# A change to a kernel

A Trainium2 kernel in raw Bass. Each change is traced through the code before it is run; then its result is given, and at the end why.

## The inputs

From the reference program:

~~~python
kernel_name = 'mk_prb_d1_jaxref_r8_51bd08'
~~~

The reference program's inputs, by name, type and shape:

~~~text
L0_attn_x: float32 [16, 256, 128]
L0_attn_W_q: float32 [128, 128]
L0_attn_W_k: float32 [128, 128]
L0_attn_W_v: float32 [128, 128]
L0_attn_W_o: float32 [128, 128]
L0_attn_gn_weight: float32 [128]
L0_attn_gn_bias: float32 [128]
L0_ffn_norm_w: float32 [128]
L0_ffn_w_macro: float32 [4, 128]
L0_ffn_w_micro: float32 [4, 2, 128]
L0_ffn_w1: float32 [8, 256, 128]
L0_ffn_w2: float32 [8, 128, 256]
~~~

## The kernel

This version passes the check below. Parts that the changes do not touch are left out, as marked.

~~~python
from contextlib import ExitStack
import concourse.bass as bass
from concourse import mybir
F32 = mybir.dt.float32
F32R = mybir.dt.float32r
ALU = mybir.AluOpType
ACT = mybir.ActivationFunctionType
AX_X = mybir.AxisListType.X
P = 128
B, T, D = 16, 256, 128
H = 16
DH = D // H
GH = 4
G = H // GH
TB = T // P
ITEM = 512
TI = ITEM // P
NI = B * T // ITEM
SLOTS = 2 * NI
E = 8
NG, PG = 4, 2
F = 256
FC = F // P
K = E * FC
LAG = 3
RING = 4
NR = NG + E
# ... lines 28 to 35 stand in the diff
                  ("qdecay", GH * T), ("kdecay", T), ("kdecay_tok", P), ("qdecay_plain", P),
                  ("headmask", P), ("causal", P), ("headmean", P)):
    CONST[_name] = (_at, _at + _w)
# ... lines 39 to 46 stand in the diff
GN_OPS = 10
def constants():
    import numpy as np
    c = np.zeros((P, NCONST), np.float32)
    def put(name, a):
        lo, hi = CONST[name]
        c[:, lo:hi] = np.asarray(a, np.float64).reshape(a.shape[0], -1)
# ... lines 54 to 56 left out
    t = np.arange(T)[None, :]
# ... lines 58 to 62 left out
    put("kdecay_tok", (g ** -np.arange(P)[None, :]).T)
# ... lines 64 to 67 left out
    put("qdecay_plain", q[:, P:T])
    put("earlier", np.tile((np.arange(NG)[:, None] > np.arange(NG)[None, :]).astype(float)[None], (P, 1, 1)))
    put("wins_needed", np.tile(np.arange(NG)[None] - 1.0, (P, 1)))
    put("minus_half", np.full((P, 8), -0.5))
# ... lines 72 to 77 stand in the diff
    eng.wait_ge(sem, value)
def program(nc, x, w_q, w_k, w_v, w_o, gn_weight, gn_bias, norm_w, w_macro, w_micro, w1, w2, const, out):
    z_dram = nc.dram_tensor("z_rounds", (2 * NI * ITEM, D), F32, kind="Internal").ap()
    xa_dram = nc.dram_tensor("x_plus_attn", (B * T, D), F32, kind="Internal").ap()
    c_dram = nc.dram_tensor("combine", (SLOTS * E * TI, P), F32, kind="Internal").ap()
    x_rows = x.rearrange("b t d -> (b t) d")
    out_rows = out.rearrange("b t d -> (b t) d")
    def item_rows(rows, i):
        return rows[bass.ds(i * ITEM, ITEM), :].rearrange("(t p) d -> p t d", p=P)
    def batch_rows(rows, b):
        return rows[bass.ds(b * T, T), :].rearrange("(t p) d -> p t d", p=P)
    with ExitStack() as ctx:
        def sb(name, shape, dt=F32):
            return ctx.enter_context(nc.sbuf_tensor(name, shape, dt))
        def bank(name):
            return ctx.enter_context(nc.psum_tensor(name, [P, 512], F32))
        def sem(name):
            return ctx.enter_context(nc.semaphore(name))
        cst = sb("cst", [P, NCONST])
        def const_of(name):
            return cst[:, CONST[name][0]:CONST[name][1]]
        ident = const_of("ident")
        vecs = sb("vecs", [P, 3])
# ... lines 101 to 106 stand in the diff
        w1hi = sb("w1hi", [P, K, P], F32R)
# ... lines 108 to 121 stand in the diff
        rstd = sb("rstd", [P, TI])
        zhi = sb("zhi", [P, 2, ITEM], F32R)
        zlo = sb("zlo", [P, 2, ITEM], F32R)
        lgT = sb("lgT", [P, ITEM])
        logit = sb("logit", [P, TI, NR])
        rt = sb("rt", [P, 24, TI * NG])
        beats = sb("beats", [P, 3, TI, NG, NG])
        combine = sb("combine_tok", [P, NG, PG, TI])
        combine_T = sb("combine_T", [E * TI, P])
        cbc = sb("cbc", [P, 2, E, ITEM])
        hf = sb("hf", [P, RING, ITEM])
# ... lines 133 to 139 left out
        xt = sb("xt", [P, TB, D])
# ... lines 141 to 155 left out
        ynT = sb("ynT", [P, T])
        xa_out = sb("xa_out", [P, TB, D])
        up = [bank(f"up{n}") for n in range(2)]
        down = [bank(f"down{n}") for n in range(2)]
        m0, m1, pp, yy = bank("m0"), bank("m1"), bank("pp"), bank("yy")
        wbank = up + down
# ... lines 162 to 172 stand in the diff
        s_base = sem("s_base")
# ... lines 174 to 179 stand in the diff
        s_whi = sem("s_whi")
        s_wlo = sem("s_wlo")
        s_ln = sem("s_ln")
        s_ln_step = sem("s_ln_step")
        s_ln_var = sem("s_ln_var")
        s_ln_pow = sem("s_ln_pow")
# ... lines 186 to 225 left out
        s_gn_ms = sem("s_gn_ms")
        s_gn_pow = sem("s_gn_pow")
        s_yn = sem("s_yn")
# ... lines 229 to 237 stand in the diff
                slot(it * 2 + 1, 1, second=True)
                slot(it * 2 + 2, 0, second=True)
            for i in range(SLOTS - 1 - 2 * pairs_alone, SLOTS - 1):
                slot(i, i % 2, second=True)
            slot(SLOTS - 1, 1, second=True, last=True)
# ... lines 243 to 278 stand in the diff
                    sp.wait_ge(s_xa_stored, (i - NI) * 32 + 32)
                    sp.dma_start(xa_in[:], item_rows(xa_dram, i - NI)).then_inc(s_xa_in, 16)
            def finish_store(i, second):
                if second:
                    sp.wait_ge(s_fin_out, at(i - NI, 1, 1))
                else:
                    sp.wait_ge(s_fin_sum, at(i, 1, 1))
                dst = item_rows(out_rows, i - NI) if second else item_rows(z_dram, i + NI)
                sp.dma_start(dst, res[:]).then_inc(s_z_stored, 16)
# ... lines 288 to 294 stand in the diff
                    sp.wait_ge(s_xT, at(i, 1, 1))
                    if first:
                        sp.wait_ge(s_z_stored, 16)
                    sp.dma_start(xt[:], batch_rows(z_dram, i + 1)).then_inc(s_xt, 16)
# ... lines 299 to 318 stand in the diff
        def _(pe):
            pe.wait_ge(s_const0, 16)
            def weights(n):
# ... lines 322 to 340 stand in the diff
                pe.wait_ge(s_zn, at(j, 1, 1))
                wait(pe, s_cT_sb, at(j, 1, 0))
                for t in range(TI):
                    mm = pe.transpose(pp[:, t * P:(t + 1) * P], zn[:, t, :], ident)
                mm.then_inc(s_zT, 1)
            def prep_logits(j, par):
                pe.wait_ge(s_zlo, at(j, 1, 1))
                pe.matmul(pp[:, :], rhi[:], zhi[:, par, :], start=True, stop=False)
                pe.matmul(pp[:, :], rlo[:], zhi[:, par, :], start=False, stop=False)
                pe.matmul(pp[:, :], rhi[:], zlo[:, par, :], start=False, stop=True).then_inc(s_lgT, 1)
            def prep_logits_back(j):
                pe.wait_ge(s_lgT_sb, at(j, 1, 1))
                for t in range(TI):
                    mm = pe.transpose(pp[:, t * P:(t + 1) * P], lgT[:, t * P:(t + 1) * P], ident)
                mm.then_inc(s_logit, 1)
            def prep_combine(j):
                pe.wait_ge(s_router, at(j, ROUTER_OPS, ROUTER_OPS))
                pe.transpose(pp[0:E * TI, 0:P], combine[:].rearrange("p g k t -> p (g k t)"), ident)\
                    .then_inc(s_cT, 1)
            def expert_up(i, par, k):
                if k == 0:
                    pe.wait_ge(s_zlo, at(i, 1, 1))
                wait(pe, s_hhi, at(i, K, k - 1))
# ... lines 364 to 366 left out
                pe.matmul(o, w1hi[:, k, :], zlo[:, par, :], start=False, stop=True).then_inc(s_up, 1)
            def expert_down(i, k):
                e, first = k // FC, k % FC == 0
                pe.wait_ge(s_hlo, at(i, K, k + 1))
                if first:
                    wait(pe, s_prod, at(i, E, e - 1))
# ... lines 373 to 375 left out
                pe.matmul(o, w2hi[:, k, :], hlo[:, k % RING, :], start=False, stop=not first)\
                    .then_inc(s_down, 1)
            def finish(i, par):
                pe.wait_ge(s_acc, at(i, E - 1, E - 1))
                pe.wait_ge(s_logit_sb, min(i + 3, SLOTS) if isinstance(i, int) else at(i, 1, 3))
                for t in range(TI):
                    mm = pe.transpose(pp[:, t * P:(t + 1) * P], acc[:, par, t * P:(t + 1) * P], ident)
                mm.then_inc(s_fin, 1)
            def ret_transpose(i):
                if isinstance(i, int) and i == 0:
                    pe.wait_ge(s_ln, 1)
# ... lines 387 to 393 stand in the diff
            def ret_qk(i):
                pe.wait_ge(s_xT_sb, at(i, 1, 1))
                pe.matmul(m1[:, 0:T], wT[:, 0, :], xT[:], start=True, stop=True)
                pe.matmul(m1[:, T:2 * T], wT[:, 1, :], xT[:], start=True, stop=True).then_inc(s_qk, 1)
            def ret_vk(i):
                for t in range(TB):
                    mm = pe.matmul(m0[:, t * T:(t + 1) * T], xT[:, t * P:(t + 1) * P],
                                   wT[:, 1:3, :].rearrange("p a n -> p (a n)"), start=True, stop=True)
                mm.then_inc(s_vk, 1)
# ... lines 403 to 407 left out
            def ret_score(i, t, g):
# ... lines 409 to 414 left out
                rows = slice(32 * g, 32 * g + 32)
                pe.matmul(o[:, :], kT[rows, t * P:(t + 1) * P], qblk[rows, :, t * P:(t + 1) * P],
                          start=True, stop=True, tile_position=(32 * g, 0)).then_inc(s_score, 1)
            def ret_av(i, t):
                pe.wait_ge(s_A, at(i, TB * G, (t + 1) * G))
                o = yy[:, t * P:(t + 1) * P]
                if t == 0:
                    wait(pe, s_wo_sb, at(i, 1, 0))
                else:
                    pe.matmul(o, state[:], q1[:], start=True, stop=False, skip_group_check=True)
                for h in range(GH):
                    for g in range(G):
                        mm = pe.matmul(yy[32 * g:32 * g + 32, t * P:(t + 1) * P],
# ... lines 428 to 430 left out
                mm.then_inc(s_av, 1)
            def ret_head_mean(i):
                pe.wait_ge(s_gn, at(i, GN_OPS, 6))
                pe.matmul(yy[:, T:T + 2], const_of("headmean"), ghm[:], start=True, stop=True)\
                    .then_inc(s_gn_ps, 1)
            def ret_out(i):
                pe.wait_ge(s_yn, at(i, 1, 1))
                for t in range(TB):
# ... lines 439 to 460 stand in the diff
                        expert_down(i, k - LAG)
                    elif not first:
                        expert_down(i - 1, k - LAG + K)
                    if k == 0:
                        ret_transpose(i)
                    if k == 1:
                        ret_qk(i)
                    if k == 2:
                        ret_vk(i)
                    if k == 1 and not first:
                        ret_head_mean(i - 1)
                    if k == 4:
# ... lines 473 to 478 stand in the diff
                        if k == 5:
                            prep_logits(i + 1, 1 - par)
                        if k == 6:
                            prep_logits_back(i + 1)
                    if k == 9 and not first:
                        finish(i - 1, 1 - par)
                    if 5 <= k < 5 + TB * G:
                        ret_score(i, (k - 5) // G, (k - 5) % G)
                    if k == 10:
                        ret_av(i, 0)
                    if k == 14:
                        ret_av(i, 1)
                    if k == 13 and not last:
                        if not first:
                            pe.wait_ge(s_fin_sum, at(i, 1, 0))
                        prep_combine(i + 1)
            slots_of(pe, slot)
            for k in range(K - LAG, K):
                expert_down(SLOTS - 1, k)
            ret_head_mean(B - 1)
            ret_out(B - 1)
# ... lines 500 to 523 stand in the diff
                act.wait_ge(s_zT, at(j, 1, 1))
                wait(act, s_up, at(j, K, -K))
                act.activation(zhi[:, par, :], pp[:, :], ACT.Copy, scale=norm_col).then_inc(s_zhi, 1)
# ... lines 527 to 529 left out
            def router_tanh(j):
                act.wait_ge(s_router, at(j, ROUTER_OPS, 5))
                act.activation(rt[:, 6, :], rt[:, 5, :], ACT.Tanh, scale=0.5).then_inc(s_tanh, 1)
                act.activation(rt[:, 7, :], rt[:, 3, :], ACT.Abs).then_inc(s_tanh, 1)
                act.wait_ge(s_tanh, at(j, 3, 2))
                act.activation(rt[:, 8, :], rt[:, 7, :], ACT.Tanh, scale=0.5).then_inc(s_tanh, 1)
            def prep_combine(j):
                act.wait_ge(s_cT, at(j, 1, 1))
                wait(act, s_c_stored, at(j, 16, 0))
                act.activation(combine_T[:], pp[0:E * TI, 0:P], ACT.Copy).then_inc(s_cT_sb, 1)
            def hidden(i, k):
                act.wait_ge(s_up, at(i, K, k + 1))
                wait(act, s_hlo, at(i, K, k + 1 - RING))
                act.activation(hf[:, k % RING, :], up[k % 2][:, :], ACT.Silu).then_inc(s_hf, 1)
                wait(act, s_down, at(i, K, k + 1 - RING))
                act.activation(hhi[:, k % RING, :], up[k % 2][:, :], ACT.Silu).then_inc(s_hhi, 1)
            def ret_xT(i):
                act.wait_ge(s_xT, at(i, 1, 1))
                wait(act, s_vk, at(i, 1, 0))
                act.activation(xT[:], m0[:, 0:T], ACT.Copy).then_inc(s_xT_sb, 1)
            def ret_v(i):
                act.wait_ge(s_vk, at(i, 1, 1))
                wait(act, s_av, at(i, TB, 0))
                for t in range(TB):
                    src = m0[:, t * T + P:(t + 1) * T].rearrange("p (g h d) -> p g h d", g=G, h=GH)
                    flat = vpad[:, t].rearrange("p g h a d -> p g (h a) d")[:, :, ::GH + 1, :]
                    act.activation(flat, src, ACT.Copy).then_inc(s_v_sb, 1)
                act.activation(v0[:], m0[:, P:T], ACT.Copy).then_inc(s_v_sb, 1)
            def ret_norm(i):
                act.wait_ge(s_gn, at(i, GN_OPS, GN_OPS))
# ... lines 560 to 580 stand in the diff
                        ret_xT(i)
                    if k == 2:
# ... lines 583 to 588 stand in the diff
                        if k == 5:
                            prep_logits(i + 1)
                        if k == 8:
                            router_tanh(i + 1)
                        if k == 13:
                            prep_combine(i + 1)
            slots_of(act, slot)
# ... lines 596 to 635 stand in the diff
            dve.memset(rlo[:].bitcast(F32), 0.0).then_inc(s_zero, 1)
            dve.memset(vpad[:].rearrange("p t g h a d -> p (t g h a d)"), 0.0).then_inc(s_zero, 1)
            def prep_mean_square(j):
# ... lines 639 to 641 left out
                dve.tensor_scalar(ms[:, 1, :], ms[:, 0, :], 1.0 / D, RMS_EPS, ALU.mult, ALU.add)\
                    .then_inc(s_ms, 1)
            def prep_low(j, par):
                dve.wait_ge(s_zhi, at(j, 1, 1))
                dve.scalar_tensor_tensor(out=zlo[:, par, :], in0=pp[:, :], scalar=norm_col,
# ... lines 647 to 658 left out
            def router(j, part):
                m = logit[:, :, 0:NG]
                u = logit[:, :, NG:NR].rearrange("p t (g k) -> p t g k", k=PG)
                def need(n):
                    dve.wait_ge(s_router, at(j, ROUTER_OPS, n))
                if part == 0:
# ... lines 665 to 674 left out
                    dve.tensor_tensor(row(5), m, wide(one(0)), ALU.subtract).then_inc(s_router, 1)
# ... lines 676 to 678 left out
                    dve.tensor_tensor(beats[:, 1], beats[:, 0], early, ALU.mult).then_inc(s_router, 1)
                if part == 1:
                    need(6)
                    dve.tensor_tensor(beats[:, 2], beats[:, 1], beats[:, 1].rearrange("p t i j -> p t j i"),
                                      ALU.subtract).then_inc(s_router, 1)
# ... lines 684 to 704 left out
                if part == 3:
                    need(14)
                    dve.tensor_tensor(row(16), row(15), row(10), ALU.mult).then_inc(s_router, 1)
# ... lines 708 to 710 left out
                    dve.tensor_tensor(row(21), row(16), row(12), ALU.mult).then_inc(s_router, 1)
                    need(17)
                    dve.scalar_tensor_tensor(out=one(19), in0=one(17), scalar=TOPK_EPS, in1=one(18),
                                             op0=ALU.mult, op1=ALU.add).then_inc(s_router, 1)
                if part == 4:
                    need(19)
                    dve.tensor_tensor(row(20), row(14), wide(one(19)), ALU.mult).then_inc(s_router, 1)
# ... lines 718 to 720 left out
                    dve.tensor_tensor(row(23), row(21), row(22), ALU.mult).then_inc(s_router, 1)
                    need(22)
                    wait(dve, s_cT, at(j, 1, 0))
                    picked = combine[:].rearrange("p g k t -> p k t g")
                    dve.tensor_tensor(picked[:, 0], row(23), row(4), ALU.mult).then_inc(s_router, 1)
                    need(23)
                    dve.tensor_tensor(picked[:, 1], row(23), picked[:, 0], ALU.subtract)\
                        .then_inc(s_router, 1)
            def low(i, k):
                dve.wait_ge(s_hhi, at(i, K, k + 1))
                wait(dve, s_down, at(i, K, k + 1 - RING))
                dve.tensor_tensor(hlo[:, k % RING, :], hf[:, k % RING, :],
# ... lines 733 to 740 stand in the diff
                    dst = prod[:, e % 2, :]
                dve.tensor_tensor(dst, down[e % 2][:, :], cbc[:, par, e, :], ALU.mult).then_inc(s_prod, 1)
# ... lines 743 to 749 stand in the diff
                if second:
                    dve.wait_ge(s_fin_sum, at(i, 1, 1))
                    dve.wait_ge(s_xa_in, at(i - NI, 16, 16))
                    dve.tensor_tensor(flat, flat, xa_in[:].rearrange("p t d -> p (t d)"), ALU.add)\
                        .then_inc(s_fin_out, 1)
            def ret_qk(i):
                dve.wait_ge(s_qk, at(i, 1, 1))
                wait(dve, s_av, at(i, TB, 0))
                dve.tensor_tensor(qblk[:], m1[:, 0:T].unsqueeze(1).broadcast_to([P, GH, T]),
                                  const_of("qdecay").rearrange("p (h t) -> p h t", h=GH), ALU.mult)\
                    .then_inc(s_qk_sb, 1)
                dve.tensor_tensor(q1[:], m1[:, P:T], const_of("qdecay_plain"), ALU.mult).then_inc(s_qk_sb, 1)
                dve.tensor_tensor(kT[:], m1[:, T:2 * T], const_of("kdecay"), ALU.mult).then_inc(s_qk_sb, 1)
            def ret_k0(i):
                dve.wait_ge(s_v_sb, at(i, V_COPIES, V_COPIES))
                dve.tensor_tensor(k0[:], m0[:, 0:P], const_of("kdecay_tok"), ALU.mult).then_inc(s_k0, 1)
# ... lines 766 to 769 left out
            def ret_mask(i, n):
                dve.wait_ge(s_score, at(i, TB * G, n + 1))
                t, g = n // G, n % G
                src = (m0, m1)[g % 2][:, :].rearrange("p (h q) -> p h q", h=GH)
                dve.tensor_tensor(A[:, t, g], src, const_of("causal").unsqueeze(1).broadcast_to([P, GH, P]),
                                  ALU.mult).then_inc(s_A, 1)
            def ret_stats(i):
                dve.wait_ge(s_av, at(i, TB, TB))
                dve.bn_stats(gst[:], yy[:, 0:T]).then_inc(s_gn, 1)
                dve.wait_ge(s_gn, at(i, GN_OPS, 1))
                me, ve, mo, vo = gst[:, 1:2], gst[:, 2:3], gst[:, 4:5], gst[:, 5:6]
                dve.tensor_scalar(ghm[:, 0:1], me, mo, 0.5, ALU.add, ALU.mult).then_inc(s_gn, 1)
                dve.tensor_tensor(gsq[:, 0:1], me, me, ALU.mult).then_inc(s_gn, 1)
                dve.tensor_scalar(gsq[:, 1:2], ve, vo, 1.0 / T, ALU.add, ALU.mult).then_inc(s_gn, 1)
                dve.wait_ge(s_gn, at(i, GN_OPS, 3))
                dve.scalar_tensor_tensor(out=gsq[:, 2:3], in0=mo, scalar=mo, in1=gsq[:, 0:1],
                                         op0=ALU.mult, op1=ALU.add).then_inc(s_gn, 1)
                dve.wait_ge(s_gn, at(i, GN_OPS, 5))
                dve.scalar_tensor_tensor(out=ghm[:, 1:2], in0=gsq[:, 2:3], scalar=0.5, in1=gsq[:, 1:2],
                                         op0=ALU.mult, op1=ALU.add).then_inc(s_gn, 1)
            def ret_var(i):
                dve.wait_ge(s_gn_ps, at(i, 1, 1))
                dve.tensor_copy(gmv[:], yy[:, T:T + 2]).then_inc(s_gn_mean, 1)
                dve.wait_ge(s_gn_mean, at(i, 1, 1))
                dve.tensor_tensor(gv[:, 0:1], gmv[:, 0:1], gmv[:, 0:1], ALU.mult).then_inc(s_gn, 1)
                dve.wait_ge(s_gn, at(i, GN_OPS, 7))
                dve.scalar_tensor_tensor(out=gv[:, 1:2], in0=gmv[:, 1:2], scalar=LN_EPS, in1=gv[:, 0:1],
                                         op0=ALU.add, op1=ALU.subtract).then_inc(s_gn, 1)
            def ret_affine(i):
                dve.wait_ge(s_gn_pow, at(i, 1, 1))
                dve.tensor_tensor(gv[:, 2:3], gst[:, 0:1], gnw_col, ALU.mult).then_inc(s_gn, 1)
                dve.wait_ge(s_gn, at(i, GN_OPS, 9))
                dve.tensor_tensor(gst[:, 1:2], gmv[:, 0:1], gv[:, 2:3], ALU.mult).then_inc(s_gn_ms, 1)
                dve.wait_ge(s_gn_ms, at(i, 1, 1))
                dve.tensor_tensor(gv[:, 3:4], gnb_col, gst[:, 1:2], ALU.subtract).then_inc(s_gn, 1)
            def ret_residual(i):
                dve.wait_ge(s_wo, at(i, 1, 1))
                dve.wait_ge(s_xres, at(i, 16, 16))
# ... lines 808 to 835 stand in the diff
                        if k >= 4:
                            weigh(i, par, (k - 4) // 2)
                        elif not first:
                            weigh(i - 1, 1 - par, E - 2 + k // 2)
                    if k == 0 and not last:
                        prep_mean_square(i + 1)
                    if k == 1:
                        ret_qk(i)
                    if k == 2 and not first:
                        ret_var(i - 1)
                    if k == 4 and not first:
                        ret_affine(i - 1)
                    if k == 2:
                        ret_k0(i)
                    if k == 4:
                        ret_state(i)
                    if k == 3 and not last:
                        prep_low(i + 1, 1 - par)
                    if k == 7 and not first:
                        ret_residual(i - 1)
                    if 5 <= k < 5 + TB * G:
                        ret_mask(i, k - 5)
                    if not last:
                        if k == 6:
                            prep_logits(i + 1)
                        if 7 <= k < 12:
# ... lines 862 to 869 stand in the diff
            ret_affine(B - 1)
            weigh(SLOTS - 1, 1, E - 2)
            weigh(SLOTS - 1, 1, E - 1)
            ret_residual(B - 1)
            finish(SLOTS - 1, True)
        @block.gpsimd
        def _(pool):
# ... lines 877 to 888 stand in the diff
                else:
                    pool.wait_ge(s_zt, at(j - 2, 16, 16))
                wait(pool, s_zT, at(j, 1, 0))
                pool.tensor_tensor(zn[:], source(j)[:], source(j)[:], ALU.mult).then_inc(s_sq, 1)
            def prep_norm(j):
                pool.wait_ge(s_ms, at(j, 2, 2))
                pool.tensor_tensor(rstd[:], ms[:, 1, :], half[:, 0:TI], ALU.pow).then_inc(s_rstd, 1)
                pool.wait_ge(s_rstd, at(j, 1, 1))
                pool.tensor_tensor(zn[:], source(j)[:], rstd[:].unsqueeze(2).broadcast_to([P, TI, D]), ALU.mult)\
                    .then_inc(s_zn, 1)
            def add(i, par, e):
                pool.wait_ge(s_prod, at(i, E, e + 1))
                if e > 1:
                    pool.wait_ge(s_acc, at(i, E - 1, e - 1))
                pool.tensor_tensor(acc[:, par, :], acc[:, par, :], prod[:, e % 2, :], ALU.add)\
                    .then_inc(s_acc, 1)
# ... lines 905 to 916 stand in the diff
                    add(i - 1, 1 - par, E - 2)
                if not last:
                    prep_norm(i + 1)
                if not first:
                    group_norm(i - 1)
# ... lines 922 to 929 stand in the diff
            add(SLOTS - 1, 1, E - 2)
            add(SLOTS - 1, 1, E - 1)
_INS = ["L0_attn_x", "L0_attn_W_q", "L0_attn_W_k", "L0_attn_W_v", "L0_attn_W_o", "L0_attn_gn_weight",
# ... lines 933 to 950 left out
~~~

## The check

Each version is built for the chip and then run in the instruction-level simulator with its race detector on. The run must end, and the outputs must be finite and agree with the reference within bounds. A version can fail by a data race, a semaphore race, a deadlock, NaN or inf, wrong values, a read of memory that it has not written, or a refusal by the build. The simulator fills memory that was never written with NaN and refuses most reads of bytes that still belong to an earlier tile. The race detector takes semaphore waits and drains, with what follows from them, as order. Queue order serves between TensorE's matmuls and transposes, except in the row-tile case below; on another engine it does not order a compute instruction's write after an earlier compute instruction's read, whatever the distance. It also counts as data races, when nothing orders them, two engines on one PSUM bank and 32-partition quadrant, reads included; two matmuls from different row tiles of one tiling mode into one bank and quadrant; and two Pool instructions in which different Q7 cores both read or both write the same 16 partitions, the cores being counted from each operand's start partition. A wait on an engine's compute instruction covers its earlier compute instructions. Most reads of SBUF or PSUM bytes last written under another tensor's name are refused, padding included.

## Change 1, to the kernel above

~~~diff
--- before.py
+++ after.py
@@ -28,8 +28,7 @@
 LN_EPS = 1e-5
 RMS_EPS = 1e-6
 TOPK_EPS = 1e-9
-LNC = NI
-LNT = B * T // P // LNC
+LNBUF = 4
 CONST = {}
 _at = 0
 for _name, _w in (("ident", P), ("earlier", NG * NG), ("wins_needed", NG), ("minus_half", 8),
@@ -39,8 +38,10 @@
     _at += _w
 NCONST = _at
 NFIRST = CONST["qdecay"][0]
+WPROJ = 1 + K // 4
 WGROUPS = 2 + 2 * K // 4
-LN_BEFORE = 3
+LN_OPS = TI + 6
+CBC_PARTS = 4
 ROUTER_OPS = 24
 V_COPIES = 3
 QK_OPS = 3
@@ -72,6 +73,8 @@
     return c
 def at(i, per_slot, nth):
     return i * per_slot + nth
+def block_of(n):
+    return (n - 1 if n < WPROJ else n - WPROJ - 1) * 4
 def wait(eng, sem, value):
     if isinstance(value, int) and value <= 0:
         return
@@ -101,6 +104,7 @@
         norm_col, gnw_col, gnb_col = (vecs[:, n:n + 1] for n in range(3))
         wnat = sb("wnat", [P, 4, D])
         rnat = sb("rnat", [NR, D])
+        spare = sb("spare", [P, 1])
         wT = sb("wT", [P, 4, D])
         rhi = sb("rhi", [P, P], F32R)
         rlo = sb("rlo", [P, P], F32R)
@@ -108,14 +112,14 @@
         w1lo = sb("w1lo", [P, K, P], F32R)
         w2hi = sb("w2hi", [P, K, P], F32R)
         w2lo = sb("w2lo", [P, K, P], F32R)
-        xall = sb("xall", [P, LNC, LNT, D])
+        xln = sb("xln", [P, LNBUF, TI, D])
         w1nat = sb("w1nat", [P, K, D])
         w2nat_sb = sb("w2nat", [P, E, F])
         w2nat = w2nat_sb[:]
         def w2nat_block(c):
             return w2nat_sb[:, c // FC, (c % FC) * P:(c % FC + 1) * P]
-        stats = sb("stats", [P, LNC, LNT, 6])
-        ln = sb("ln", [P, LNC, 6, LNT])
+        stats = sb("stats", [P, TI, 6])
+        ln = sb("ln", [P, 6, TI])
         zt = sb("zt", [P, TI, D])
         zn = sb("zn", [P, TI, D])
         ms = sb("ms", [P, 2, TI])
@@ -162,11 +166,12 @@
         s_const0 = sem("s_const0")
         s_const = sem("s_const")
         s_vecs = sem("s_vecs")
+        s_vecs2 = sem("s_vecs2")
         s_wnat = sem("s_wnat")
         s_rnat = sem("s_rnat")
         s_w1nat = sem("s_w1nat")
         s_w2nat = sem("s_w2nat")
-        s_xall = [sem(f"s_xall{n}") for n in range(LNC)]
+        s_xln = sem("s_xln")
         s_zt = sem("s_zt")
         s_xt = sem("s_xt")
         s_xres = sem("s_xres")
@@ -174,6 +179,7 @@
         s_xa_in = sem("s_xa_in")
         s_cbc = sem("s_cbc")
         s_z_stored = sem("s_z_stored")
+        s_piece_stored = sem("s_piece_stored")
         s_xa_stored = sem("s_xa_stored")
         s_c_stored = sem("s_c_stored")
         s_wtp = sem("s_wtp")
@@ -229,9 +235,14 @@
         s_wo = sem("s_wo")
         s_wo_sb = sem("s_wo_sb")
         s_zero = sem("s_zero")
+        def buf_of(c, par):
+            return xln[:, c] if isinstance(c, int) else xln[:, 1 - par]
         def slots_of(eng, slot, pairs_alone=0):
             slot(0, 0, first=True)
-            with eng.Fori(0, NI // 2) as it:
+            with eng.Fori(0, NI // 4) as it:
+                slot(it * 2 + 1, 1, norm=True)
+                slot(it * 2 + 2, 0, norm=True)
+            with eng.Fori(NI // 4, NI // 2) as it:
                 slot(it * 2 + 1, 1)
                 slot(it * 2 + 2, 0)
             with eng.Fori(NI // 2, NI - 1 - pairs_alone) as it:
@@ -243,36 +254,41 @@
         block = ctx.enter_context(nc.Block())
         @block.sync
         def _(sp):
-            x_pieces = x_rows.rearrange("(c t p) d -> c p t d", c=LNC, p=P)
-            z_pieces = z_dram[0:B * T, :].rearrange("(c t p) d -> c p t d", c=LNC, p=P)
-            sp.dma_start(xall[:, 0], x_pieces[0]).then_inc(s_xall[0], 16)
+            def load_piece(c, par):
+                sp.dma_start(buf_of(c, par), item_rows(x_rows, c)).then_inc(s_xln, 16)
+            def store_piece(c, par):
+                sp.wait_ge(s_ln, at(c, 1, 1))
+                stored = s_z_stored if isinstance(c, int) and c == 0 else s_piece_stored
+                sp.dma_start(item_rows(z_dram, c), buf_of(c, par)).then_inc(stored, 16)
+            load_piece(0, 0)
             sp.dma_start(cst[:, 0:NFIRST], const[:, 0:NFIRST]).then_inc(s_const0, 16)
             for n, w in enumerate((w_q, w_k, w_v, w_o)):
                 sp.dma_start(wnat[:, n, :], w).then_inc(s_wnat, 16)
-            sp.dma_start(xall[:, 1], x_pieces[1]).then_inc(s_xall[1], 16)
+            sp.wait_ge(s_xln, 16)
+            load_piece(1, 0)
             sp.dma_start(cst[:, NFIRST:], const[:, NFIRST:]).then_inc(s_const, 16)
-            for n in range(2, LNC):
-                sp.dma_start(xall[:, n], x_pieces[n]).then_inc(s_xall[n], 16)
+            for c in (2, 3):
+                sp.wait_ge(s_xln, at(c, 16, 0))
+                load_piece(c, 0)
             sp.dma_start(xres[:], batch_rows(x_rows, 0)).then_inc(s_xres, 16)
-            def store_piece(n):
-                sp.wait_ge(s_ln, n + 1)
-                sp.dma_start(z_pieces[n], xall[:, n]).then_inc(s_z_stored, 16)
-            store_piece(0)
-            def load_item(j, stored):
+            store_piece(0, 0)
+            def load_item(j):
                 sp.wait_ge(s_zn, at(j, 1, 0))
-                sp.wait_ge(s_z_stored, stored * 16)
                 sp.dma_start(zt[:], item_rows(z_dram, j)).then_inc(s_zt, 16)
-            def spread(j, par, prods):
+            def spread(j, par, prods, parts=1):
                 sp.wait_ge(s_cT_sb, at(j, 1, 1))
                 rows = c_dram[bass.ds(j * (E * TI), E * TI), :]
                 sp.dma_start(rows, combine_T[:]).then_inc(s_c_stored, 16)
                 wait(sp, s_prod, prods)
                 sp.wait_ge(s_c_stored, at(j, 16, 16))
-                flat = rows.rearrange("(o r) p -> o (r p)", o=1).broadcast_to([P, E * ITEM])
-                sp.dma_start(cbc[:, par].rearrange("p e t -> p (e t)"), flat).then_inc(s_cbc, 16)
-            spread(0, 0, 0)
-            for n in range(1, LN_BEFORE):
-                store_piece(n)
+                flat = rows.rearrange("(o r) p -> o (r p)", o=1)
+                dst = cbc[:, par].rearrange("p e t -> p (e t)")
+                step = E * ITEM // parts
+                for n in range(parts):
+                    cols = slice(n * step, (n + 1) * step)
+                    sp.dma_start(dst[:, cols], flat[:, cols].broadcast_to([P, step])).then_inc(s_cbc, 16)
+            spread(0, 0, 0, CBC_PARTS)
+            store_piece(1, 0)
             def finish_loads(i, second):
                 sp.dma_start(base[:], item_rows(z_dram, i)).then_inc(s_base, 16)
                 if second:
@@ -288,7 +304,11 @@
             def store_retention(b):
                 sp.wait_ge(s_wo_sb, at(b, 1, 1))
                 sp.dma_start(batch_rows(xa_dram, b), xa_out[:]).then_inc(s_xa_stored, 16)
-            def slot(i, par, first=False, second=False, last=False):
+            def slot(i, par, first=False, norm=False, second=False, last=False):
+                if norm:
+                    c = i + 3
+                    sp.wait_ge(s_piece_stored, at(c, 16, -32))
+                    load_piece(c, par)
                 if not first:
                     finish_loads(i - 1, second)
                 if not last:
@@ -299,20 +319,32 @@
                 if not first:
                     store_retention(i - 1)
                     sp.dma_start(xres[:], batch_rows(x_rows, i)).then_inc(s_xres, 16)
-                if not last and not (isinstance(i, int) and i == SLOTS - 2):
-                    load_item(i + 2, LN_BEFORE if first else LNC + i - 1)
                 if first:
-                    for n in range(LN_BEFORE, LNC):
-                        store_piece(n)
-                else:
+                    store_piece(2, 0)
+                    sp.wait_ge(s_piece_stored, 32)
+                    load_item(2)
+                elif norm:
+                    j = i + 2
+                    sp.wait_ge(s_piece_stored, at(j, 16, 0))
+                    load_item(j)
+                elif not last and not (isinstance(i, int) and i == SLOTS - 2):
+                    sp.wait_ge(s_piece_stored, 16 * (NI - 1))
+                    sp.wait_ge(s_z_stored, at(i, 16, 0))
+                    load_item(i + 2)
+                if not first:
                     finish_store(i - 1, second)
+                if first:
+                    store_piece(3, 0)
                 if not last:
                     spread(i + 1, 1 - par, at(i, E, 0))
+                if norm:
+                    store_piece(i + 3, par)
             slots_of(sp, slot, pairs_alone=1)
             store_retention(B - 1)
             finish_loads(SLOTS - 1, True)
             finish_store(SLOTS - 1, True)
-            sp.wait_ge(s_z_stored, 16 * (LNC + SLOTS))
+            sp.wait_ge(s_z_stored, 16 * (1 + SLOTS))
+            sp.wait_ge(s_piece_stored, 16 * (NI - 1))
             sp.wait_ge(s_xa_stored, 16 * B)
             sp.wait_ge(s_c_stored, 16 * SLOTS)
         @block.tensor
@@ -322,19 +354,19 @@
                 o = wbank[n % 4]
                 if n >= 4:
                     pe.wait_ge(s_whi, n - 3)
-                    wait(pe, s_wlo, n - 4)
+                    pe.wait_ge(s_wlo, n - 3)
                 if n == 0:
+                    pe.wait_ge(s_rnat, 32)
+                    mm = pe.transpose(o[:, 0:NR], rnat[:, :], ident[0:NR, 0:NR])
+                elif n == WPROJ:
                     pe.wait_ge(s_wnat, 64)
                     for m in range(4):
                         mm = pe.transpose(o[:, m * P:(m + 1) * P], wnat[:, m, :], ident)
-                elif n == 1:
-                    pe.wait_ge(s_rnat, 32)
-                    mm = pe.transpose(o[:, 0:NR], rnat[:, :], ident[0:NR, 0:NR])
                 else:
-                    pe.wait_ge(s_w1nat if n < 2 + K // 4 else s_w2nat, 16)
+                    pe.wait_ge(s_w1nat if n < WPROJ else s_w2nat, 16)
                     for m in range(4):
-                        c = (n - 2) * 4 + m
-                        src = w1nat[:, c, :] if c < K else w2nat_block(c - K)
+                        c = block_of(n) + m
+                        src = w1nat[:, c, :] if n < WPROJ else w2nat_block(c)
                         mm = pe.transpose(o[:, m * P:(m + 1) * P], src, ident)
                 mm.then_inc(s_wtp, 1)
             def prep_transpose(j, par):
@@ -387,7 +419,7 @@
                 else:
                     pe.wait_ge(s_xt, at(i - 1, 16, 16))
                 wait(pe, s_A, at(i, TB * G, 0))
-                src = xall[:, 0] if isinstance(i, int) and i == 0 else xt
+                src = xln[:, 0] if isinstance(i, int) and i == 0 else xt
                 for t in range(TB):
                     mm = pe.transpose(m0[:, t * P:(t + 1) * P], src[:, t, :], ident)
                 mm.then_inc(s_xT, 1)
@@ -439,22 +471,18 @@
                     mm = pe.matmul(yy[:, T + t * P:T + (t + 1) * P], ynT[:, t * P:(t + 1) * P], wT[:, 3, :],
                                    start=True, stop=True)
                 mm.then_inc(s_wo, 1)
-            for n in range(4):
+            for n in range(WPROJ):
                 weights(n)
             prep_transpose(0, 0)
-            weights(4)
-            weights(5)
             prep_logits(0, 0)
-            weights(6)
-            weights(7)
+            weights(WPROJ)
             prep_logits_back(0)
-            weights(8)
-            weights(9)
-            prep_combine(0)
+            for n in range(WPROJ + 1, WGROUPS):
+                weights(n)
             pe.wait_ge(s_whi, WGROUPS)
-            pe.wait_ge(s_wlo, WGROUPS - 1)
+            pe.wait_ge(s_wlo, WGROUPS)
             pe.wait_ge(s_const, 16)
-            def slot(i, par, first=False, second=False, last=False):
+            def slot(i, par, first=False, norm=False, second=False, last=False):
                 for k in range(K):
                     expert_up(i, par, k)
                     if k >= LAG:
@@ -473,6 +501,8 @@
                         ret_state(i)
                     if k == 6 and not first:
                         ret_out(i - 1)
+                    if k == 2 and first:
+                        prep_combine(0)
                     if not last:
                         if k == 3:
                             prep_transpose(i + 1, 1 - par)
@@ -500,24 +530,23 @@
             finish(SLOTS - 1, 1)
         @block.scalar
         def _(act):
+            act.dma_start(w1nat[:], w1.rearrange("e (c p) d -> p (e c) d", p=P)).then_inc(s_w1nat, 16)
             act.dma_start(rnat[0:NG, :], w_macro).then_inc(s_rnat, 16)
             act.dma_start(rnat[NG:NR, :], w_micro.rearrange("g e d -> (g e) d")).then_inc(s_rnat, 16)
             act.dma_start(vecs[:, 0:1], norm_w.rearrange("(p o) -> p o", o=1)).then_inc(s_vecs, 16)
-            act.dma_start(vecs[:, 1:2], gn_weight.rearrange("(p o) -> p o", o=1)).then_inc(s_vecs, 16)
-            act.dma_start(vecs[:, 2:3], gn_bias.rearrange("(p o) -> p o", o=1)).then_inc(s_vecs, 16)
-            act.dma_start(w1nat[:], w1.rearrange("e (c p) d -> p (e c) d", p=P)).then_inc(s_w1nat, 16)
             act.dma_start(w2nat, w2.rearrange("e d f -> d e f")).then_inc(s_w2nat, 16)
+            act.dma_start(vecs[:, 1:2], gn_weight.rearrange("(p o) -> p o", o=1)).then_inc(s_vecs2, 16)
+            act.dma_start(vecs[:, 2:3], gn_bias.rearrange("(p o) -> p o", o=1)).then_inc(s_vecs2, 16)
             def weights(n):
                 act.wait_ge(s_wtp, n + 1)
                 if n == 0:
-                    dst, src = wT[:].rearrange("p a n -> p (a n)"), wbank[0][:, :]
-                elif n == 1:
                     act.wait_ge(s_zero, 2)
-                    dst, src = rhi[:, 0:NR], wbank[1][:, 0:NR]
+                    dst, src = rhi[:, 0:NR], wbank[0][:, 0:NR]
+                elif n == WPROJ:
+                    dst, src = wT[:].rearrange("p a n -> p (a n)"), wbank[n % 4][:, :]
                 else:
-                    c = (n - 2) * 4
-                    dst = (w1hi[:, c:c + 4, :] if c < K else w2hi[:, c - K:c - K + 4, :])\
-                        .rearrange("p a n -> p (a n)")
+                    c = block_of(n)
+                    dst = (w1hi if n < WPROJ else w2hi)[:, c:c + 4, :].rearrange("p a n -> p (a n)")
                     src = wbank[n % 4][:, :]
                 act.activation(dst, src, ACT.Copy).then_inc(s_whi, 1)
             def prep_high(j, par):
@@ -560,21 +589,18 @@
                 wait(act, s_wo, at(i, 1, 0))
                 act.activation(ynT[:], yy[:, 0:T], ACT.Identity, scale=gv[:, 2:3], bias=gv[:, 3:4])\
                     .then_inc(s_yn, 1)
-            for n in range(4):
+            for n in range(WPROJ):
                 weights(n)
-            act.wait_ge(s_vecs, 48)
+            act.wait_ge(s_vecs, 16)
             prep_high(0, 0)
-            weights(4)
-            weights(5)
             prep_logits(0)
-            weights(6)
-            weights(7)
-            router_tanh(0)
-            weights(8)
-            weights(9)
-            prep_combine(0)
+            weights(WPROJ)
+            for n in range(WPROJ + 1, WGROUPS):
+                weights(n)
+                if n == WPROJ + 1:
+                    router_tanh(0)
             act.wait_ge(s_zero, 3)
-            def slot(i, par, first=False, second=False, last=False):
+            def slot(i, par, first=False, norm=False, second=False, last=False):
                 for k in range(K):
                     hidden(i, k)
                     if k == 0:
@@ -583,6 +609,8 @@
                         ret_v(i)
                     if k == 4 and not first:
                         ret_norm(i - 1)
+                    if k == 2 and first:
+                        prep_combine(0)
                     if not last:
                         if k == 3:
                             prep_high(i + 1, 1 - par)
@@ -596,40 +624,44 @@
             ret_norm(B - 1)
         @block.vector
         def _(dve):
-            ops = LNT + 6
-            def layernorm(c):
+            def layernorm_stats(c, par):
                 def need(n):
-                    dve.wait_ge(s_ln_step, at(c, ops, n))
-                dve.wait_ge(s_xall[c], 16)
-                for t in range(LNT):
-                    dve.bn_stats(stats[:, c, t, :], xall[:, c, t, :]).then_inc(s_ln_step, 1)
-                me, ve, mo, vo = (stats[:, c, :, f] for f in (1, 2, 4, 5))
-                mean2, diff, v2, sq, var, mean = (ln[:, c, f, :] for f in range(6))
-                need(LNT)
+                    dve.wait_ge(s_ln_step, at(c, LN_OPS, n))
+                x = buf_of(c, par)
+                dve.wait_ge(s_xln, at(c, 16, 16))
+                for t in range(TI):
+                    dve.bn_stats(stats[:, t, :], x[:, t, :]).then_inc(s_ln_step, 1)
+                me, ve, mo, vo = (stats[:, :, f] for f in (1, 2, 4, 5))
+                mean2, diff, v2, sq, var, mean = (ln[:, f, :] for f in range(6))
+                need(TI)
                 dve.tensor_tensor(diff, me, mo, ALU.subtract).then_inc(s_ln_step, 1)
                 dve.tensor_tensor(v2, ve, vo, ALU.add).then_inc(s_ln_step, 1)
                 dve.tensor_tensor(mean2, me, mo, ALU.add).then_inc(s_ln_step, 1)
-                need(LNT + 2)
+                need(TI + 2)
                 dve.tensor_tensor(sq, diff, diff, ALU.mult).then_inc(s_ln_step, 1)
                 dve.tensor_scalar(v2, v2, 1.0 / D, LN_EPS, ALU.mult, ALU.add).then_inc(s_ln_step, 1)
-                need(LNT + 5)
+                need(TI + 5)
                 dve.scalar_tensor_tensor(out=var, in0=sq, scalar=0.25, in1=v2, op0=ALU.mult, op1=ALU.add)\
                     .then_inc(s_ln_var, 1)
                 dve.tensor_scalar(mean, mean2, 0.5, None, ALU.mult).then_inc(s_ln_step, 1)
-                need(LNT + 6)
-                dve.wait_ge(s_ln_pow, c + 1)
-                for t in range(LNT):
-                    last = dve.tensor_scalar(xall[:, c, t, :], xall[:, c, t, :], ln[:, c, 5, t:t + 1],
-                                             ln[:, c, 0, t:t + 1], ALU.subtract, ALU.mult)
+            def layernorm_apply(c, par):
+                x = buf_of(c, par)
+                dve.wait_ge(s_ln_step, at(c, LN_OPS, LN_OPS))
+                dve.wait_ge(s_ln_pow, at(c, 1, 1))
+                for t in range(TI):
+                    last = dve.tensor_scalar(x[:, t, :], x[:, t, :], ln[:, 5, t:t + 1],
+                                             ln[:, 0, t:t + 1], ALU.subtract, ALU.mult)
                 last.then_inc(s_ln, 1)
             def weights(n):
                 dve.wait_ge(s_whi, n + 1)
-                c = (n - 2) * 4
-                if n == 1:
-                    dst, src, hi = rlo[:, 0:NR], wbank[1][:, 0:NR], rhi[:, 0:NR]
+                if n == WPROJ:
+                    dst, src, hi = spare[:, 0:1], wbank[n % 4][:, 0:1], wT[:, 0, 0:1]
+                elif n == 0:
+                    dst, src, hi = rlo[:, 0:NR], wbank[0][:, 0:NR], rhi[:, 0:NR]
                 else:
-                    his, los = (w1hi, w1lo) if c < K else (w2hi, w2lo)
-                    dst, hi = (a[:, c % K:c % K + 4, :].rearrange("p a n -> p (a n)") for a in (los, his))
+                    c = block_of(n)
+                    his, los = (w1hi, w1lo) if n < WPROJ else (w2hi, w2lo)
+                    dst, hi = (a[:, c:c + 4, :].rearrange("p a n -> p (a n)") for a in (los, his))
                     src = wbank[n % 4][:, :]
                 dve.tensor_tensor(dst, src, hi.bitcast(F32), ALU.subtract).then_inc(s_wlo, 1)
             dve.memset(rhi[:].bitcast(F32), 0.0).then_inc(s_zero, 1)
@@ -733,8 +765,11 @@
                                   hhi[:, k % RING, :].bitcast(F32), ALU.subtract).then_inc(s_hlo, 1)
             def weigh(i, par, e):
                 dve.wait_ge(s_down, at(i, K, FC * (e + 1)))
+                if isinstance(i, int) and i == 0:
+                    dve.wait_ge(s_cbc, 16 * (e * CBC_PARTS // E + 1))
+                elif e == 0:
+                    dve.wait_ge(s_cbc, at(i, 16, 16 * CBC_PARTS))
                 if e == 0:
-                    dve.wait_ge(s_cbc, at(i, 16, 16))
                     dst = acc[:, par, :]
                 else:
                     wait(dve, s_acc, at(i, E - 1, e - 2) if e >= 2 else at(i, E - 1, 0))
@@ -743,7 +778,7 @@
             def finish(i, second):
                 dve.wait_ge(s_fin, at(i, 1, 1))
                 dve.wait_ge(s_base, at(i, 16, 16))
-                dve.wait_ge(s_z_stored, (i + LNC) * 16)
+                dve.wait_ge(s_z_stored, at(i, 16, 16))
                 flat = res[:].rearrange("p t d -> p (t d)")
                 dve.tensor_tensor(flat, pp[:, :], base[:].rearrange("p t d -> p (t d)"), ALU.add)\
                     .then_inc(s_fin_sum, 1)
@@ -808,28 +843,29 @@
                 wait(dve, s_xa_stored, at(i, 16, 0))
                 dve.tensor_tensor(xa_out[:].rearrange("p t d -> p (t d)"), yy[:, T:2 * T],
                                   xres[:].rearrange("p t d -> p (t d)"), ALU.add).then_inc(s_wo_sb, 1)
-            layernorm(0)
+            layernorm_stats(0, 0)
+            layernorm_apply(0, 0)
             prep_mean_square(0)
             dve.wait_ge(s_zero, 3)
-            for n in range(1, 4):
+            for n in range(WPROJ):
                 weights(n)
-            dve.wait_ge(s_vecs, 48)
+            dve.wait_ge(s_vecs, 16)
             prep_low(0, 0)
-            weights(4)
-            weights(5)
-            layernorm(1)
+            weights(WPROJ)
+            layernorm_stats(1, 0)
             prep_logits(0)
             router(0, 0)
-            weights(6)
+            weights(WPROJ + 1)
             router(0, 1)
-            weights(7)
+            weights(WPROJ + 2)
             router(0, 2)
-            weights(8)
+            weights(WPROJ + 3)
             router(0, 3)
-            weights(9)
             router(0, 4)
-            layernorm(2)
-            def slot(i, par, first=False, second=False, last=False):
+            weights(WPROJ + 4)
+            layernorm_apply(1, 0)
+            dve.wait_ge(s_vecs2, 32)
+            def slot(i, par, first=False, norm=False, second=False, last=False):
                 for k in range(K):
                     low(i, k)
                     if k % 2 == 0:
@@ -862,8 +898,14 @@
                             router(i + 1, k - 7)
                     if k == 9 and not first:
                         finish(i - 1, second)
-                    if first and k >= 4 and k % 2 == 1 and LN_BEFORE + (k - 5) // 2 < LNC:
-                        layernorm(LN_BEFORE + (k - 5) // 2)
+                    if first and k == 5:
+                        layernorm_stats(2, par)
+                    if first and k == 7:
+                        layernorm_apply(2, par)
+                    if (first or norm) and k == 9:
+                        layernorm_stats(3 if first else i + 3, par)
+                    if (first or norm) and k == 12:
+                        layernorm_apply(3 if first else i + 3, par)
                 ret_stats(i)
             slots_of(dve, slot)
             ret_var(B - 1)
@@ -877,12 +919,11 @@
             half = const_of("minus_half")
             pool.wait_ge(s_const0, 16)
             def layernorm(c):
-                pool.wait_ge(s_ln_var, c + 1)
-                pool.wait_ge(s_ln_step, at(c, LNT + 6, LNT + 6))
-                pool.tensor_tensor(ln[:, c, 0, :], ln[:, c, 4, :], half[:, 0:LNT], ALU.pow)\
-                    .then_inc(s_ln_pow, 1)
+                pool.wait_ge(s_ln_var, at(c, 1, 1))
+                pool.wait_ge(s_ln_step, at(c, LN_OPS, LN_OPS))
+                pool.tensor_tensor(ln[:, 0, :], ln[:, 4, :], half[:, 0:TI], ALU.pow).then_inc(s_ln_pow, 1)
             def source(j):
-                return xall[:, j] if isinstance(j, int) and j < 2 else zt
+                return xln[:, j] if isinstance(j, int) and j < 2 else zt
             def prep_square(j):
                 if isinstance(j, int) and j < 2:
                     pool.wait_ge(s_ln, j + 1)
@@ -905,12 +946,11 @@
             layernorm(0)
             prep_square(0)
             prep_norm(0)
-            for c in range(1, LN_BEFORE):
-                layernorm(c)
+            layernorm(1)
             def group_norm(b):
                 pool.wait_ge(s_gn, at(b, GN_OPS, 8))
                 pool.tensor_tensor(gst[:, 0:1], gv[:, 1:2], half[:, 0:1], ALU.pow).then_inc(s_gn_pow, 1)
-            def slot(i, par, first=False, second=False, last=False):
+            def slot(i, par, first=False, norm=False, second=False, last=False):
                 if not last:
                     prep_square(i + 1)
                 if not first:
@@ -922,8 +962,10 @@
                 if not first:
                     add(i - 1, 1 - par, E - 1)
                 for e in range(1, E - 2):
-                    if first:
-                        layernorm(LN_BEFORE + e - 1)
+                    if first and e == 1:
+                        layernorm(2)
+                    if (first or norm) and e == 3:
+                        layernorm(3 if first else i + 3)
                     add(i, par, e)
             slots_of(pool, slot)
             group_norm(B - 1)
~~~

### Trace

1. The hunks, in order.
- Constants: LNC and LNT go. LNBUF=4, WPROJ=1+16//4=5, LN_OPS=10 and CBC_PARTS=4 come; WGROUPS stays 10. `block_of` is new.
- Buffers: `xall` (8 pieces) becomes `xln` (4). `stats` and `ln` lose their piece axis. `spare` [P,1] is new.
- Semaphores: `s_vecs2`, `s_xln` (one in place of eight) and `s_piece_stored`.
- `slots_of`: slots 1..4 get `norm=True`.
- SP: piece loads are serialised, stores are split over two semaphores, and `spread` gains `parts`.
- PE, ACT and DVE: weight groups are reordered and `prep_combine(0)` moves to slot 0, k=2.
- DVE: layernorm is split into stats and apply; `weigh` and `finish` get new waits.
- Pool: layernorm runs in slots 0 to 4.

2. Weight groups. Group 0 is the router, 1..4 are w1 (`block_of` gives 0,4,8,12), 5 is the projections and 6..9 are w2 (0..12). PE waits for both `s_whi` and `s_wlo` at n-3, so group 4 waits for 1 and group 9 for 6. Does DVE increment `s_wlo` ten times? Group 5 writes `spare` from one PSUM column and `wT[:, 0, 0:1]` after `dve.wait_ge(s_whi, n + 1)`. That is one PSUM input and one SBUF input, both written. The count is 10, as PE's final wait needs.

3. Could the prologue deadlock? PE does 0..4, transpose, logits, 5, logits_back, 6..9. ACT does 0..4, high, logits, 5, 6, tanh, 7..9. DVE does layernorm 0, 0..4, low, 5, stats(1), logits, router part 0, 6, and so on. `router_tanh(0)` needs router value 5, produced before DVE's group 6. Each wait points backwards, so the chain moves. `prep_combine(0)` at k=2 needs router value 24, which DVE finishes before its slot 0.

4. Reuse of the one `ln` buffer. Can stats(3) at k=9 overwrite `ln[:, 0]` while apply(2) at k=7 still reads it? The write of mean2 follows `need(TI)`, value 34, a wait on a bn_stats issued after apply(2). A wait on an engine's compute instruction covers its earlier compute instructions, so that order exists. For `stats` itself, `layernorm_apply` waits at(c,10,10), which includes all its readers. Pool's read of `ln[:, 4]` is closed by `s_ln_pow`.

5. Reuse of `xln`. Slot 1 has par 1, so piece 4 goes to buffer 0; slot 2 puts piece 5 in buffer 1; 6 and 7 repeat. Before piece 4, SP has waited `s_xT` 1 (PE's read), `s_z_stored` 16 (the store of piece 0) and `s_zn` 2 from `load_item(2)` (Pool's reads). For piece 6 the earlier wait at(4,16,0)=64 in slot 2 shows piece 4 stored before piece 5 is issued. The buffers are safe.

6. Counts on the shared DMA semaphores. `s_xln`: load 1 follows a wait of 16, load 2 of 32, load 3 of 48, and load 4 follows `s_ln` 4, behind DVE's wait of 64. One load is in flight at a time. `s_piece_stored`: slot 0 waits 32 before store 3; slot 1 waits 48 before store 4; slot 4 waits 96 before store 7. The last is 112=16·7. `s_z_stored`: piece 0 plus sixteen finish stores gives 17·16, and `finish(i)` needs 16+16i. These agree.

7. Pool against DVE in slot 0: layernorm(2) before add 1 needs stats at k=5; weigh(3) at k=10 needs add 1. Layernorm(3) follows add 2, whose product comes at k=8; stats(3) are at k=9 and apply at k=12. No cycle. Slots 1..4 follow the same pattern.

8. `spread(0, 0, 0, CBC_PARTS)`. The step is 4096//4=1024 columns, two experts per part. The loop is `for n in range(parts):` with `sp.dma_start(dst[:, cols], ...).then_inc(s_cbc, 16)` and no wait inside. Four DMAs are thus in flight on `s_cbc`, up to 64. DVE waits `16 * (e * CBC_PARTS // E + 1)`: 16 for e=0 and 1, 32 for 2 and 3, 48 for 4 and 5, 64 for 6 and 7. Does 16 mean that columns 0..1023 have landed? The DMA page of the Trainium skill says a DMA's increments come from up to 16 engines that finish independently, and that with two DMAs in flight on one semaphore the later one's early completions can fill the earlier one's count. So 16 may be made of some increments from part 0 and some from part 1, with part of columns 0..1023 stale.

9. Can another line close this? SP's waits on `s_cT_sb` and `s_c_stored` precede the first part. Between the parts and `weigh(0, 0, e)` DVE has no other wait on part 0: `s_down`, `s_hhi` and `s_score` come from PE and ACT, which have no wait on it either. The four transfers share SP's queue, but the same page says completion there is not FIFO. The wait of 16 in the passing kernel for piece 0 had other stores issued behind it, but between them SP waited `s_c_stored` 16 on a DMA issued after store 0, and such increments are strongly ordered behind earlier writes on their engines. Nothing of that sort stands between the parts.

10. Later items: `spread(1)` also adds to `s_cbc`, and item 1 waits at(1,16,64)=80, the full sum. Only item 0's partial waits are exposed.

11. Weighing: weights, layernorm, `xln` reuse and slot order all close. The fault met first is at `weigh(0, 0, 0)`: a wait of 16 that increments of four unordered DMAs can meet. It is in the program on every schedule, so a semaphore race is the forecast. The doubt is whether the detector takes DMAs from one queue as completing in order; if it does, the version passes. The stale `cbc` read is the same fault seen as a data race.

Verdict before the run: it fails with a semaphore race (chance of passing: 33 in 100).

### Result

The version failed with a semaphore race.

~~~text
SemaphoreRace: DVE (I-4383) waits for semaphore $114 s_cbc >= 16, which can be met by SP (I-71) (incremented it to 16) and also by SP (I-74) (incremented it to 64): on hardware the wait may pass after either.
~~~

## Trying a fix

Steps 8, 9 and 11 found this fault. I-71 and I-74 are likely parts 0 and 3 of spread(0), whose increments end at 16 and 64, and DVE's I-4383 is the wait for 16. A second gap: slot 1 passes a register i - 1, so experts 6 and 7 of item 0 skip that branch and never wait for part 3.

~~~diff
--- before.py
+++ after.py
@@ -179,4 +179,5 @@
         s_xa_in = sem("s_xa_in")
         s_cbc = sem("s_cbc")
+        s_cbc0 = [sem(f"s_cbc0_{n}") for n in range(CBC_PARTS)]
         s_z_stored = sem("s_z_stored")
         s_piece_stored = sem("s_piece_stored")
@@ -287,5 +288,6 @@
                 for n in range(parts):
                     cols = slice(n * step, (n + 1) * step)
-                    sp.dma_start(dst[:, cols], flat[:, cols].broadcast_to([P, step])).then_inc(s_cbc, 16)
+                    landed = s_cbc0[n] if parts > 1 else s_cbc
+                    sp.dma_start(dst[:, cols], flat[:, cols].broadcast_to([P, step])).then_inc(landed, 16)
             spread(0, 0, 0, CBC_PARTS)
             store_piece(1, 0)
@@ -767,7 +769,9 @@
                 dve.wait_ge(s_down, at(i, K, FC * (e + 1)))
                 if isinstance(i, int) and i == 0:
-                    dve.wait_ge(s_cbc, 16 * (e * CBC_PARTS // E + 1))
+                    dve.wait_ge(s_cbc0[e * CBC_PARTS // E], 16)
+                    if e == E - 3:
+                        dve.wait_ge(s_cbc0[CBC_PARTS - 1], 16)
                 elif e == 0:
-                    dve.wait_ge(s_cbc, at(i, 16, 16 * CBC_PARTS))
+                    dve.wait_ge(s_cbc, at(i, 16, 0))
                 if e == 0:
                     dst = acc[:, par, :]
~~~

Each part now has its own semaphore, so 16 can only mean that part has landed. At expert 5, the last of item 0 in slot 0, DVE also waits for part 3, which covers experts 6 and 7 in slot 1. s_cbc counts items from 1, so item i needs 16 * i; spread(2) follows the router work that DVE does after its wait for item 1. Four more semaphores should fit. A fault hidden in the layernorm or buffer reuse is the remaining risk. Chance of passing: 79 in 100.

The patched version passed the check.

The run confirms that one semaphore per part ends the reported race; the patched version was not run on a chip. The added wait at `e == E - 3` closes the gap for experts 6 and 7, though no run tested that hunk alone. The patch cures the fault and keeps the four-part split. It gives up one overlap: expert 5, which reads part 2, now also waits for part 3.

## Why change 1 failed

The deciding rule is the Trainium skill's DMA page: a DMA's increments come from engines that finish independently, so a count shared by DMAs in flight does not show, short of their full sum, which one has landed. By that rule a chip is harmed too; no run on a chip shows it.

The kernel before the change sent one `cbc` DMA per item, and its `e == 0` wait covered all eight experts, 6 and 7 included.

The second gap has its own rule: a wait protects a later read only if it is executed and covers the bytes read. The `e == 0` wait sufficed while it stood for the whole item. Once it stands for one part, the experts weighed from slot 1 need a wait of their own or one made earlier on DVE.

The trace in hindsight. Step 8 decided it, with the right cause for the reported race.

False steps:
- Step 8, "64 for 6 and 7": slot 0 reaches only e=0 to 5 (k=4 to 14). `weigh(i - 1, 1 - par, E - 2 + k // 2)` runs in the loop, where `isinstance(i, int)` fails and e is not 0, so no `s_cbc` wait is made.
- Step 10, "Only item 0's partial waits are exposed": experts 6 and 7 also read part 3, columns 3072 to 4095, before the wait of 80. The patched version lacks this fault.

Step 5's "before piece 5 is issued" holds only of the store of piece 5: in slot 2 its load is issued before the wait of 64. The conclusion for piece 6 stands, since that load comes in slot 3.

Step 9's ordering of store 0 needs both DMAs on the same engines. It holds: their outermost dims, 128 and 32 rows, give 16 engines each by the DMA page's rule. The result settles step 11's doubt: the detector does not take SP's issue order as DMA completion order here. Its "if it does, the version passes" does not follow, since experts 6 and 7 would still read part 3 with no `s_cbc` wait for it.

To carry over. When one DMA is split into parts with partial waits, check that no partial wait can be met by increments of a part in flight that it does not stand for. Check also that every consumer executes a wait for its part or is ordered after one, including those called from a loop where an `isinstance(i, int)` test fails.
